# A change to a kernel

A Trainium2 kernel in raw Bass. Each change is traced through the code before it is run; then its result is given, and at the end why.

## The inputs

From the reference program:

~~~python
kernel_name = 'mk_xattn_ffn_d4_seqx_r8_6072d8'
~~~

The reference program's inputs, by name, type and shape:

~~~text
x: float32 [4, 512, 128]
ctx_1024: float32 [4, 32, 128]
mask_B_ik0: int32 [4]
mask_Bx1xSxS2_bk1: bool [4, 1, 512, 32]
L0_xattn_Wq: float32 [128, 512]
L0_xattn_Wk: float32 [128, 512]
L0_xattn_Wv: float32 [128, 512]
L0_xattn_Wo: float32 [512, 128]
L0_xattn_bo: float32 [128]
L0_ffn_gate_w: float32 [8, 128]
L0_ffn_gate_b: float32 [8]
L0_ffn_expert_bias: float32 [8]
L0_ffn_w1: float32 [8, 128, 512]
L0_ffn_b1: float32 [8, 512]
L0_ffn_w2: float32 [8, 512, 128]
L0_ffn_b2: float32 [8, 128]
L1_xattn_Wq: float32 [128, 128]
L1_xattn_Wk: float32 [128, 128]
L1_xattn_Wv: float32 [128, 128]
L1_xattn_Wo: float32 [128, 128]
L1_ffn_gate: float32 [128, 16]
L1_ffn_W1: float32 [16, 128, 256]
L1_ffn_b1: float32 [16, 256]
L1_ffn_W2: float32 [16, 256, 128]
L1_ffn_b2: float32 [16, 128]
L2_xattn_Wq: float32 [128, 128]
L2_xattn_bq: float32 [128]
L2_xattn_Wk: float32 [128, 128]
L2_xattn_bk: float32 [128]
L2_xattn_Wv: float32 [128, 128]
L2_xattn_bv: float32 [128]
L2_xattn_Wo: float32 [128, 128]
L2_xattn_bo: float32 [128]
L2_ffn_fast_b: float32 [16, 16]
L2_ffn_w_fc: float32 [512, 128]
L2_ffn_w_proj: float32 [128, 512]
L2_ffn_u: float32 [512, 16]
L2_ffn_v: float32 [16, 128]
L2_ffn_gate: float32 []
L3_xattn_Wq: float32 [128, 128]
L3_xattn_Wk: float32 [128, 128]
L3_xattn_Wv: float32 [128, 128]
L3_xattn_Wo: float32 [128, 128]
L3_ffn_signatures_raw: float32 [64, 128]
L3_ffn_knot_values: float32 [8]
L3_ffn_temperature: float32 [1]
L3_ffn_compress_w1: float32 [128, 32]
L3_ffn_compress_b1: float32 [32]
L3_ffn_compress_w2: float32 [32, 2]
L3_ffn_compress_b2: float32 [2]
L3_ffn_spline_w1: float32 [64, 2, 16]
L3_ffn_spline_b1: float32 [64, 16]
L3_ffn_spline_w2: float32 [64, 16, 1]
L3_ffn_spline_b2: float32 [64, 1]
L3_ffn_directions: float32 [64, 128]
L3_ffn_norm_gamma: float32 [128]
L3_ffn_norm_beta: float32 [128]
L3_ffn_output_scale: float32 [1]
~~~

## The kernel

This version passes the check below. Parts that the changes do not touch are left out, as marked.

~~~python
from contextlib import ExitStack
import concourse.bass as bass
from concourse import mybir
F32 = mybir.dt.float32
F32R = mybir.dt.float32r
U8 = mybir.dt.uint8
I32 = mybir.dt.int32
ALU = mybir.AluOpType
ACT = mybir.ActivationFunctionType
AX_X = mybir.AxisListType.X
P = 128
B, S, D = 4, 512, 128
W = S // P
SK = 32
H0, DH0, KW = 8, 64, 8
H, DH = 16, 8
# ... lines 17 to 20 left out
MOE = {1: (8, 4), 3: (16, 2)}
# ... lines 22 to 30 left out
SLOT_TILES = {l: T * TOPK[l] + MOE[l][0] - 1 for l in MOE}
# ... lines 32 to 37 left out
EARLY = {1: 4, 3: 12}
# ... lines 39 to 51 left out
def build(nc, A, out):
    ctx = ExitStack()
    with ctx:
# ... lines 55 to 61 left out
        bank = [ctx.enter_context(nc.psum_tensor(f"bank{i}", [P, 512], F32)) for i in range(8)]
        xT_ps, s_ps, e_ps, o_ps, y_ps = bank[0], bank[2:4], bank[4:6], [bank[6], bank[1]], bank[7]
# ... lines 64 to 66 left out
        mask16 = sb("mask16", H)
# ... lines 68 to 103 left out
        aB = {2: sb("aB2", B * 512), 4: VW0, 6: sb("aB6", B * 512)}
# ... lines 105 to 109 left out
        mx = sb("mx", 2 * H)
# ... lines 111 to 113 left out
        rs = sb("rs", 2 * H)
        on = sb("on", S)
        oT = sb("oT", S)
        xnT_all = sb("xnT_all", B * S)
# ... lines 118 to 189 left out
        sc7 = aB[4][:, 0:T * (NT + COMP)]
# ... lines 191 to 229 left out
        s_aB = sem("s_aB")
# ... lines 231 to 236 left out
        s_s = sem("s_s")
# ... lines 238 to 272 left out
        s_gat = [sem(f"s_gat{i}") for i in range(max(UNDER_WAY.values()))]
        s_yp = [sem(f"s_yp{r}") for r in range(PLACES)]
        s_scat = [sem(f"s_scat{b}") for b in range(B)]
        s_xs = [sem(f"s_xs{r}") for r in range(PLACES)]
        s_xt = sem("s_xt")
        s_xc = sem("s_xc")
        s_wc = sem("s_wc")
        s_hh = sem("s_hh")
        s_hr = sem("s_hr")
        s_my = sem("s_my")
        s_yb = sem("s_yb")
        s_ys = [sem(f"s_ys{r}") for r in range(PLACES)]
        s_gad = sem("s_gad")
        s_sum = sem("s_sum")
        s_h5, s_r5, s_q5 = sem("s_h5"), sem("s_r5"), sem("s_q5")
        s_sc, s_h7, s_hg7, s_cb7, s_th7 = (sem(n) for n in (
            "s_sc", "s_h7", "s_hg7", "s_cb7", "s_th7"))
        s_sg, s_ex, s_oh, s_ohP, s_ohT, s_tb, s_par, s_pw7, s_o7, s_op7 = (sem(n) for n in (
            "s_sg", "s_ex", "s_oh", "s_ohP", "s_ohT", "s_tb", "s_par", "s_pw7", "s_o7", "s_op7"))
        s_xb = sem("s_xb")
        s_ev = sem("s_ev")
        s_n7 = sem("s_n7")
        s_out = sem("s_out")
        def tile_of(buf, i, n=P):
            return buf[:, i * n:(i + 1) * n]
        def kept_of(l, b):
# ... lines 299 to 304 stand in the diff
            return bank[6][:, 0:(W + 1) * MOE[1][0]] if l == 1 else bank[0][:, 128:128 + (W + 1) * MOE[3][0]]
        def list_no(l):
            return 0 if l == 1 else 2
        def early_bank(l):
            return bank[7] if l == 1 else bank[3]
        def own_store(s):
            return s in SHARE
        def known_at(l, s):
            k = EARLY[l] + s - FROM[l]
            return (k,) if EARLY[l] <= k < SLOT_TILES[l] else ()
        def stored(l, s):
            u = s % PLACES
            if l == 3 and own_store(s):
                return s_yp[u], 16 * own_stores(u, s)
            return s_ys[u], 16 * (placed_by(l, u, s + 1) - (own_stores(u, s) if l == 3 else 0))
        def own_stores(u, s):
            return sum(own_store(k) for k in range(u, s + 1, PLACES))
        def placed_by(l, u, s):
            done = {1: 0, 3: len(range(u, SLOT_TILES[1], PLACES))}[l]
            return done + len(range(u, s, PLACES))
        res_before = {0: 0, 2: 4, 4: 8, 5: 12, 6: 16}
        att_before = {2: 0, 4: 4, 6: 8}
        moe_before = {1: 0, 3: 4}
        tile_before = {1: 0, 3: SLOT_TILES[1]}
        def placed(n):
            return s_scat[n % PLACED], 16 * (W + n // PLACED + 1)
# ... lines 331 to 511 left out
        def _(pool):
# ... lines 513 to 599 left out
            for b in range(B):
                nc.gpsimd.tensor_tensor(kB2[:, b * 512:(b + 1) * 512].rearrange("p (h j) -> p h j", h=H),
                                        kT[:, b * SK:(b + 1) * SK].unsqueeze(1).to_broadcast([P, H, SK]),
                                        mask16[:, :].unsqueeze(2).to_broadcast([P, H, SK]), ALU.mult).then_inc(s_kB, 1)
# ... lines 604 to 647 left out
            def subtract(t):
# ... lines 649 to 652 left out
                nc.gpsimd.tensor_tensor(tile_of(e_sb, t % 2, 512).rearrange("p (h j) -> p h j", h=H),
                                        tile_of(s_sb, t % 2, 512).rearrange("p (h j) -> p h j", h=H),
                                        mx[:, (t % 2) * H:(t % 2 + 1) * H].unsqueeze(2).to_broadcast([P, H, SK]), ALU.subtract).then_inc(s_sub, 1)
# ... lines 656 to 710 left out
        def _(dve):
# ... lines 712 to 740 left out
            def masked_keys(l):
                dve.wait_ge(s_kT, AL.index(l) + 1)
# ... lines 743 to 746 left out
            def masked_values(l):
                dve.wait_ge(s_v, AL.index(l) + 1)
                vb = vB[l][:, :].rearrange("p (t c) -> p t c", c=VC)
                v.tensor_tensor(vb[:, :, 0:HC * DH].rearrange("p t (h d) -> p t h d", h=HC),
                                bank[VALUES[l]][:, :].rearrange("p (t h d) -> p t h d", h=HC, d=DH),
                                mask4[:, :].unsqueeze(1).unsqueeze(3).to_broadcast([P, B * 4, HC, DH]), ALU.mult)
                if l == 4:
                    v.tensor_tensor(bo4[:, :], bo4[:, :], bank[2][:, 256:256 + D], ALU.add)
                v.tensor_copy(vb[:, :, HC * DH:VC], mask4[:, :].unsqueeze(1).to_broadcast([P, B * 4, HC])).then_inc(s_vB, 1)
# ... lines 756 to 773 left out
            def prepare5(stage):
                if stage == 0:
                    dve.wait_ge(s_c5, loads["s_c5"])
                    scale_of(wfc, 0, 4)
                elif stage == 1:
                    ternary(wfc, 0, 4)
                elif stage == 2:
                    dve.wait_ge(s_p5, 1)
                    v.tensor_copy(wfcT[:, :], bank[0][:, :])
                    scale_of(wpj, 0, 1)
                elif stage == 3:
                    ternary(wpj, 0, 1)
                elif stage == 4:
                    dve.wait_ge(s_p5, 2)
                    v.tensor_copy(wpjT[:, :], bank[1][:, :]).then_inc(s_v5, 1)
                    dve.wait_ge(s_p5, 3)
                    v.tensor_copy(t1[:, :], bank[0][0:16, 0:P]).then_inc(s_v5, 1)
                else:
                    dve.wait_ge(s_p5, 4)
                    v.scalar_tensor_tensor(wfcT[:, :], bank[1][:, :], gate5[:, 0:1], wfcT[:, :], ALU.mult, ALU.add).then_inc(s_v5, 1)
            def prepare7(stage):
                if stage == 1:
                    prepare7_clusters()
                    return
                dve.wait_ge(s_c7, loads["s_c7"])
                v.tensor_scalar(sgq[:, 0:NT], raw[:, :], 0.3, None, ALU.is_gt)
                v.tensor_scalar(sgq[:, NT:2 * NT], raw[:, :], -0.3, None, ALU.is_lt)
                dve.drain()
                v.tensor_tensor(sgq[:, 0:NT], sgq[:, 0:NT], sgq[:, NT:2 * NT], ALU.subtract)
                dve.drain()
                v.tensor_tensor(sgq[:, 0:NT], sgq[:, 0:NT], raw[:, :], ALU.subtract)
                dve.drain()
                sigs = rhs7[:, CL:CL + NT]
                v.tensor_tensor(sigs, raw[:, :], sgq[:, 0:NT], ALU.add)
                dve.drain()
# ... lines 809 to 827 left out
            def w_scores(b):
                s = s_ps[b % 2][:, 0:256].rearrange("p (g j) -> p g j", j=KW)
# ... lines 830 to 858 left out
            def gating(l, b):
                E = MOE[l][0]
                w_ = [P, W, E]
                def tiles(buf):
                    return buf[:, 0:W * E].rearrange("p (w e) -> p w e", w=W)
                if l == 1:
                    dve.wait_ge(s_g, b + 1)
                    dve.wait_ge(s_rstd, norm_no(1, b) + 1)
                    if b == 0:
                        dve.wait_ge(s_c0, loads["s_c0"])
                        dve.wait_ge(s_bo8, 2)
                    v.tensor_tensor(tiles(gv), tiles(bank[1]), of_norm(rstd, 1, b).unsqueeze(2).to_broadcast(w_), ALU.mult).then_inc(s_gr, 1)
                    dve.drain()
                    v.tensor_tensor(tiles(gv), tiles(gv), gbe[:, :].unsqueeze(1).to_broadcast(w_), ALU.add)
                    dve.drain()
                    first_largest(tiles(gsel), tiles(gv), E, W).then_inc(s_sel, 1)
                    return
                dve.wait_ge(s_g, B + b + 1)
                for w in range(W):
                    t = b * W + w
                    v.max(tile_of(top, t, 8), xT_ps[:, w * E:(w + 1) * E])
                dve.drain()
                for w in range(W):
                    t = b * W + w
                    v.max_index(tile_of(top_i, w, 8), tile_of(top, t, 8), xT_ps[:, w * E:(w + 1) * E])
                dve.drain()
                v.tensor_copy(top_f[:, :], top_i[:, :])
                dve.drain()
                ranked = top_f[:, :].rearrange("p (w k) -> p k w", w=W)[:, 0:3]
                chosen = choice[:, :].rearrange("p (k w e) -> p k w e", k=3, w=W)
                each = [P, 3, W, E]
                v.tensor_tensor(chosen, iota[:, :].unsqueeze(1).unsqueeze(1).to_broadcast(each), ranked.unsqueeze(3).to_broadcast(each), ALU.is_equal)
                dve.drain()
                v.tensor_reduce(gsel[:, 0:W * E], choice[:, :].rearrange("p (k n) -> p n k", k=3), AX_X, ALU.add).then_inc(s_sel, 1)
            def route(l, b):
                E = MOE[l][0]
                K, n = TOPK[l], W * E
                dve.wait_ge(s_rank, (b + 1) if l == 1 else B + b + 1)
                placed = ranks_at(l)
                picks = gsel if l == 1 else choice
                v.tensor_tensor(slot_at[:, 0:n].rearrange("p (w e) -> p w e", w=W), placed[:, 0:n].rearrange("p (w e) -> p w e", w=W),
                                kept_of(l, b - 1).unsqueeze(1).to_broadcast([P, W, E]), ALU.add)
                v.tensor_tensor(kept_of(l, b), kept_of(l, b - 1), placed[:, n:n + E], ALU.add).then_inc(s_rk, 1)
                dve.drain()
                if l == 1 and b == 3:
                    v.tensor_scalar(zero_at[0:1, :], kept_of(l, 3)[0:1, :], 1.0, None, ALU.add).then_inc(s_za, 1)
                v.tensor_tensor(slot_k[:, 0:K * n].rearrange("p (k n) -> p k n", k=K), picks[:, 0:K * n].rearrange("p (k n) -> p k n", k=K),
                                slot_at[:, 0:n].unsqueeze(1).to_broadcast([P, K, n]), ALU.mult)
                dve.drain()
                v.tensor_reduce(slot_f[:, 0:K * W], slot_k[:, 0:K * n].rearrange("p (t e) -> p t e", e=E), AX_X, ALU.add)
                dve.drain()
                v.tensor_copy(slots[:, :].rearrange("p (k t) -> p k t", k=3)[:, 0:K, b * W:(b + 1) * W],
                              slot_f[:, 0:K * W].rearrange("p (k w) -> p k w", k=K)).then_inc(s_slot, 1)
            def early_list(l, stage):
                E, M, NS, Z = MOE[l][0], EARLY[l], SLOT_TILES[l], SLOT_TILES[3]
# ... lines 914 to 935 left out
                else:
                    dve.wait_ge(s_lr, no + 1)
                    v.tensor_scalar(filled[0:E, Z - NS:Z], at[0:E, 320:320 + NS], float(P), None, ALU.mult)
                    v.tensor_copy(at_list[l][:, 0:M], at[0:1, 256:256 + M])
                    v.tensor_copy(es_late[l][:, LAG:LAG + M], at[0:1, 272:272 + M]).then_inc(s_es, 1)
            def tile_list(l, stage):
                E, NS, Q, M = MOE[l][0], SLOT_TILES[l], segs[l], EARLY[l]
                no, Z = list_no(l), SLOT_TILES[3]
                if stage == 0:
                    n = B * NS
# ... lines 946 to 948 left out
                    v.scalar_tensor_tensor(filled[0:E, Z:Z + n].rearrange("p (b n) -> p b n", b=B), rounded[0:E, 0:n].rearrange("p (b n) -> p b n", b=B), ROUND,
                                           filled[0:E, Z - NS:Z].unsqueeze(1).to_broadcast([E, B, NS]), ALU.subtract, ALU.max)
                    dve.drain()
                    v.tensor_tensor(lens[0:E, 0:n], filled[0:E, Z:Z + n], filled[0:E, Z - NS:Z - NS + n], ALU.subtract).then_inc(s_ln, 1)
                elif stage == 1:
                    found = list_bank(l)[0:NS, 256:256 + 3 * Q + 2]
                    dve.wait_ge(s_le, no + 2)
                    v.tensor_scalar(reach[l][0:NS, 1:Q + 1], found[:, 0:Q], number[0:NS, 0:1], None, ALU.is_le)
                    dve.drain()
                    v.tensor_tensor(one_seg[0:NS, 0:Q + 1], reach[l][0:NS, 0:Q + 1], reach[l][0:NS, 1:Q + 2], ALU.subtract)
                    dve.drain()
                    both = picked[0:NS, 0:2 * (Q + 1)].rearrange("p (i q) -> p i q", i=2)
                    v.tensor_tensor(both, one_seg[0:NS, 0:Q + 1].unsqueeze(1).to_broadcast([NS, 2, Q + 1]),
                                    found[:, Q:3 * Q + 2].rearrange("p (i q) -> p i q", i=2), ALU.mult)
                    dve.drain()
                    v.tensor_reduce(of_f[0:NS, 0:2], both, AX_X, ALU.add).then_inc(s_lo, 1)
                else:
                    dve.wait_ge(s_lr, no + 2)
                    v.tensor_copy(at_list[l][:, M:NS], list_bank(l)[0:1, M:NS])
                    v.tensor_copy(es_late[l][:, LAG + M:LAG + NS], list_bank(l)[0:1, 64 + M:64 + NS]).then_inc(s_es, 1)
# ... lines 969 to 1016 left out
            masked_values(2)
# ... lines 1018 to 1031 left out
            w_scores(1)
            fold_bias(0)
            w_probs(0)
            w_scores(2)
            fold_bias(1)
            w_probs(1)
            add_w(0)
            w_scores(3)
            fold_bias(2)
            w_probs(2)
            add_w(1)
            gating(1, 0)
            fold_bias(3)
            w_probs(3)
            add_w(2)
            route(1, 0)
            gating(1, 1)
            add_w(3)
            route(1, 1)
            gating(1, 2)
            route(1, 2)
            early_list(1, 0)
            gating(1, 3)
            early_list(1, 1)
            early_list(1, 2)
            route(1, 3)
# ... lines 1058 to 1064 stand in the diff
                    v.tensor_tensor(s[0:SK], s[0:SK], cap4[0:SK, :].unsqueeze(1).to_broadcast([SK, H, SK]), ALU.min)
                    dve.drain()
                if l == 6:
                    if t >= 2:
                        dve.wait_ge(s_sub, g - 1)
                    kept = tile_of(s_sb, t % 2, 512).rearrange("p (h j) -> p h j", h=H)
                    v.tensor_tensor(kept, s, cap6[:, t * SK:(t + 1) * SK].unsqueeze(1).to_broadcast([P, H, SK]), ALU.min).then_inc(s_cs, 1)
                    dve.drain()
                    v.tensor_reduce(m, kept, AX_X, ALU.max).then_inc(s_mx, 1)
                    return
                v.tensor_reduce(m, s, AX_X, ALU.max)
                dve.drain()
                if t >= 2:
                    dve.wait_ge(s_e, g - 1)
                v.tensor_tensor(tile_of(e_sb, t % 2, 512).rearrange("p (h j) -> p h j", h=H), s,
                                m.unsqueeze(2).to_broadcast([P, H, SK]), ALU.subtract).then_inc(s_sub, 1)
            def normalise(l, p):
                g = att_before[l] * W + 2 * p
                o = o_ps[p % 2][:, 0:8 * VC].rearrange("p (c v) -> p c v", c=8)
                r = rs[:, :].rearrange("p (c h) -> p c h", c=8)
                dve.wait_ge(s_o, g + 2)
                v.reciprocal(r, o[:, :, HC * DH:VC])
                dve.drain()
                if p % 2 == 0 and p:
                    dve.wait_ge(s_oP, att_before[l] + p // 2)
                v.tensor_tensor(tile_of(on, p % 2, 2 * P).rearrange("p (c h d) -> p c h d", c=8, h=HC),
                                o[:, :, 0:HC * DH].rearrange("p c (h d) -> p c h d", h=HC),
                                r.unsqueeze(3).to_broadcast([P, 8, HC, DH]), ALU.mult).then_inc(s_on, 1)
            def period(l, t):
                if 0 <= t + 1 < T:
                    max_sub(l, t + 1)
# ... lines 1096 to 1127 left out
            def moe(l):
# ... lines 1129 to 1131 left out
                    if s >= PLACES:
                        dve.wait_ge(*stored(l, s - PLACES))
                    dve.wait_ge(s_my, s + (tb + 1))
                    v.tensor_tensor(tile_of(ys, s % PLACES), bank[6 + s % 2][:, 0:P], b2all[:, bass.ds(e * P, P)], ALU.add).then_inc(s_yb, 1)
                def weight(s, e):
                    if s >= RING:
                        dve.wait_ge(s_hh, s + (tb + 1 - RING))
                    v.tensor_copy(w1s[l][s % RING], wall[:, bass.ds(e * n, n)]).then_inc(s_wc, 1)
                NS = SLOT_TILES[l]
                if l == 1:
                    dve.wait_ge(s_wall, 32)
                    dve.wait_ge(s_b2l, 16)
                else:
                    dve.wait_ge(s_wall, 64)
                    dve.wait_ge(s_b2l, 32)
                dve.wait_ge(s_es, list_no(l) + 1)
                experts = dict(enumerate(v_loads(es_late[l][0:1, LAG:LAG + EARLY[l]], E)))
                for s in range(NS):
                    experts.pop(s - LAG - 1, None)
                    if s == FROM[l]:
                        dve.wait_ge(s_es, list_no(l) + 2)
                    for k in known_at(l, s):
                        experts[k] = v_loads(es_late[l][0:1, k + LAG:k + LAG + 1], E)[0]
                    weight(s, experts[s])
                    if s >= LAG:
                        add_bias(s - LAG, experts[s - LAG])
# ... lines 1158 to 1163 stand in the diff
                    add_bias(s, experts[s])
                if l == 3:
                    add_experts(3, 1, (2,))
                    stats_of(norm_no(4, 1), 1)
            def v_loads(src, E):
                _, values = nc.values_load_multi_w_load_instructions(src, engines=(mybir.EngineType.DVE,), min_val=0, max_val=E - 1,
                                                                        skip_runtime_bounds_check_because="a minimum on the chip bounds them")
                return values
            def beside(l, s):
# ... lines 1173 to 1183 stand in the diff
                    if s == 7:
                        masked_values(6)
                    if s == 12:
                        dve.wait_ge(s_set, 11)
                        v.copy_predicated(cap6[:, :], mask_u8[:, :], neg3[:, :])
                    if s in (10, 18):
                        gate_weights((s - 10) // 8)
                    if s in (50, 52, 54):
                        add_experts(3, 0, ((s - 50) // 2,))
                    if s == 56:
                        stats_of(norm_no(4, 0), 0)
            moe(1)
# ... lines 1196 to 1218 stand in the diff
            masked_keys(4)
# ... lines 1220 to 1228 stand in the diff
                for c in range(4):
                    r = tile_of(r5, c % 2, S)
                    dve.wait_ge(s_r5, b * 4 + (c + 1))
                    v.tensor_tensor(tile_of(h_sb, (b % 2) * 4 + c, S), r, r, ALU.mult).then_inc(s_q5, 1)
            for t in range(-1, 18):
                period(4, t)
            squares(0)
            squares(1)
            period(4, 20)
            for b in range(2):
                add_y(5, b)
                stats_of(24 + b, b)
                squares(b + 2)
            add_y(5, 2)
            stats_of(26, 2)
            add_y(5, 3)
            def c7_(i):
                return c7[:, i * T * 8:(i + 1) * T * 8]
            def per_tile(i):
                return c7_(i).rearrange("p (w n) -> p w n", w=T)
            n_sc = CL + NT + COMP
            half = T // 2
            def tiles_of(hf):
                return slice(hf * half, (hf + 1) * half)
            def of_half(i, hf):
                return c7_(i)[:, hf * half * 8:(hf + 1) * half * 8]
# ... lines 1255 to 1383 left out
        def _(act):
# ... lines 1385 to 1390 left out
            def all_of(b):
                return tile_of(xnT_all, b, S)
# ... lines 1393 to 1417 left out
            def turned(l, b):
                n = norm_no(l, b)
                act.wait_ge(s_xT, n + 1)
                if l == 4:
                    a.activation(all_of(b), xT_ps[:, :], ACT.Identity, bias=ones[:, 0:1]).then_inc(s_xnT, 1)
                else:
                    a.copy(all_of(b), xT_ps[:, :]).then_inc(s_xnT, 1)
# ... lines 1425 to 1439 left out
            def period(l, t):
                if l == 6 and t == 4:
                    turned(6, 3)
                if t >= 11 and t % W == 3 and t < 11 + T:
                    turned(l + 1, (t - 11) // W)
                if 0 <= t < T:
                    copy(l, t)
                if l == 4 and t - 1 in LATE:
                    turned(4, LATE.index(t - 1) + 1)
# ... lines 1449 to 1452 left out
                if l == 4 and t in LATE:
                    normed(4, LATE.index(t) + 1)
# ... lines 1455 to 1458 left out
            def prepare2(stage):
# ... lines 1460 to 1462 left out
                else:
                    b = stage - 1
                    act.wait_ge(s_a, b + 1)
                    a.copy(aB[2][:, b * 512:(b + 1) * 512], bank[b % 2][:, :]).then_inc(s_aB, 1)
# ... lines 1467 to 1471 left out
            def products(l, parts=range(4)):
                for g in parts:
                    act.wait_ge(s_a, 4 * AL.index(l) + g + 1)
                    a.copy(aB[l][:, :].rearrange("p (b g n) -> p g b n", b=B, g=4)[:, g],
                           bank[PRODUCTS[l][g]][:, :].rearrange("p (b n) -> p b n", b=B)).then_inc(s_aB, 1)
            def moe(l):
                E, C = MOE[l]
                tb = tile_before[l]
                NS = SLOT_TILES[l]
# ... lines 1481 to 1485 left out
                def relu(s, e):
                    u = s % 2
                    act.wait_ge(s_hh, s + (tb + 1))
                    if s >= 2 or tb:
                        act.wait_ge(s_my, s + (tb - 1))
                    for c in range(C):
                        i = a.activation(hT[:, u * 512 + c * P:u * 512 + (c + 1) * P], bank[2 + u][:, c * P:(c + 1) * P],
                                         ACT.Relu, bias=b1[l][:, bass.ds(e * C + c, 1)])
                    i.then_inc(s_hr, 1)
                def experts_of(at, count):
                    _, values = nc.values_load_multi_w_load_instructions(es_late[l][0:1, bass.ds(at, count)], engines=(mybir.EngineType.Activation,), min_val=0, max_val=E - 1,
                                                                         skip_runtime_bounds_check_because="one line of a segment is read for each slot")
                    return values
                act.wait_ge(s_es, list_no(l) + 1)
                experts = dict(enumerate(experts_of(LAG, EARLY[l])))
                for s in range(NS):
                    if s == FROM[l]:
                        act.wait_ge(s_es, list_no(l) + 2)
                    for k in known_at(l, s):
                        experts[k] = experts_of(k + LAG, 1)[0]
                    rows(s)
                    if s >= 1:
                        relu(s - 1, experts.pop(s - 1))
                    if l == 3 and 9 <= s < 13:
                        products(6, (s - 9,))
                    if l == 3 and s == 14:
# ... lines 1512 to 1519 stand in the diff
            first_xT(0)
            act.wait_ge(s_kP, 1)
            a.activation(kT0[:, :], bank[0][:, :], ACT.Copy, scale=DH0 ** -0.5).then_inc(s_k0, 1)
            act.wait_ge(s_aP, 1)
            a0 = A0[:, :].rearrange("p (t h j) -> p h t j", h=H0, j=KW)
            for g in range(2):
                for h in range(4):
                    i = a.copy(a0[:, 2 * h + g], bank[2 + g][:, h * P:(h + 1) * P].rearrange("p (t j) -> p t j", j=KW))
            i.then_inc(s_a0, 1)
            first_xT(1)
            first_xT(2)
            prepare2(0)
            first_xT(3)
            w_exp(0)
            w_exp(1)
            prepare2(1)
            w_copy(0)
            prepare2(2)
            w_exp(2)
            w_copy(1)
            prepare2(3)
            turned(1, 0)
            prepare2(4)
            w_exp(3)
            turned(1, 1)
            w_copy(2)
            normed(1, 0)
            w_copy(3)
            turned(1, 2)
            normed(1, 1)
            turned(1, 3)
            normed(1, 2)
            normed(1, 3)
# ... lines 1553 to 1560 stand in the diff
                    turned(3, (t - 6) // W)
                if 0 <= t < T:
                    copy(2, t)
                if t + 1 < T:
                    exp(2, t + 1)
                if t >= 7 and t % W == 3:
                    normed(3, (t - 7) // W)
            for t in range(-1, 17):
                period2(t)
            keys46()
            period2(17)
            period2(18)
            period2(19)
            products(4)
            moe(3)
            def relu5(b):
                for c in range(4):
                    act.wait_ge(s_h5, b * 4 + (c + 1))
                    if b or c >= 2:
                        act.wait_ge(s_q5, b * 4 + (c - 1))
                    a.activation(tile_of(r5, c % 2, S), bank[2 + c][:, :], ACT.Relu).then_inc(s_r5, 1)
            for t in range(-1, 18):
                period(4, t)
            relu5(0)
            for t in (18, 19):
                period(4, t)
# ... lines 1587 to 1591 left out
            turned(6, 0)
            relu5(3)
            normed(6, 1)
            turned(6, 1)
            normed(6, 2)
            period(6, -1)
            turned(6, 2)
# ... lines 1599 to 1629 left out
            turned(7, 2)
            normed(7, 3)
            turned(7, 3)
# ... lines 1633 to 1658 left out
        def _(pe):
# ... lines 1660 to 1699 left out
            def w_scores(b):
# ... lines 1701 to 1705 left out
                for w in range(W):
                    i = mm(s_ps[b % 2][:, w * 64:(w + 1) * 64], tile_of(xnT_all, b * W + w), A0[:, (b * W + w) * 64:(b * W + w + 1) * 64], start=True, stop=True)
# ... lines 1708 to 1728 left out
            def logits(l, b):
                E = MOE[l][0]
                pe.wait_ge(s_xnT, 4 * l + b + 1)
                if l == 1:
                    pe.wait_ge(s_aB, B)
# ... lines 1734 to 1737 left out
                for w in range(W):
                    i = mm(out_[:, w * E:(w + 1) * E], tile_of(xnT_all, b * W + w), g_, start=True, stop=True)
                i.then_inc(s_g, 1)
            def ranks(l, b):
                E = MOE[l][0]
                out_ = ranks_at(l)
                pe.wait_ge(s_sel, (b + 1) if l == 1 else B + b + 1)
                if b:
                    pe.wait_ge(s_rk, b if l == 1 else B + b)
                elif l == 1:
                    pe.wait_ge(s_c0, loads["s_c0"])
                    pe.wait_ge(s_vw, B)
                mm(out_[:, 0:(W + 1) * E], tri[:, :], gsel[:, 0:(W + 1) * E], start=True, stop=False, skip_group_check=True)
                for t in range(W):
                    i = mm(out_[:, (t + 1) * E:(W + 1) * E].rearrange("p (n e) -> p n e", e=E), ones[:, :],
                           gsel[:, t * E:(t + 1) * E].unsqueeze(1).to_broadcast([P, W - t, E]), start=False, stop=(t == W - 1), skip_group_check=True)
                i.then_inc(s_rank, 1)
            def early_list(l, stage):
                E, M, NS = MOE[l][0], EARLY[l], SLOT_TILES[l]
                no, at = list_no(l), early_bank(l)
                Q = WHOLE * E
# ... lines 1759 to 1772 left out
                else:
# ... lines 1774 to 1776 left out
                    for k in range(WHOLE):
                        i = mm(at[0:E, 320:320 + NS], one_seg[0:M, k * E:(k + 1) * E], ones[0:M, 0:NS], start=(k == 0), stop=(k == WHOLE - 1))
                    i.then_inc(s_lr, 1)
            def tile_list(l, stage):
                E, NS, Q, N = MOE[l][0], SLOT_TILES[l], segs[l], 3 * segs[l] + 2
                no, at, Z = list_no(l), list_bank(l), SLOT_TILES[3]
                if stage == 0:
                    pe.wait_ge(s_es, no + 1)
                    pe.wait_ge(s_rk, B if l == 1 else 2 * B)
                    mm(at[0:E, 0:B * NS], less0[0:1, 0:E], onerow[0:1, 0:B * NS], start=True, stop=False, skip_group_check=True)
                    for b in range(B):
                        m = mm(at[0:E, b * NS:(b + 1) * NS], kept_of(l, b)[0:1, :], onerow[0:1, 0:NS], start=False, stop=(b == B - 1), skip_group_check=True)
                    m.then_inc(s_lc, 1)
                elif stage == 1:
                    pe.wait_ge(s_ln, no + 2)
                    mm(at[0:NS, 256:256 + N], slot_no[0:2, 0:NS], span_at[l][0:2, 0:N], start=True, stop=False, skip_group_check=True)
                    mm(at[0:NS, 256 + Q:256 + 2 * Q], filled[0:E, Z - NS:Z], span_to[l][0:E, 2 * KINDS * Q:], start=False, stop=False, skip_group_check=True)
                    for k in range(KINDS):
                        i = mm(at[0:NS, 256:256 + 2 * Q], lens[0:E, k * NS:(k + 1) * NS], span_to[l][0:E, 2 * k * Q:2 * (k + 1) * Q], start=False, stop=(k == KINDS - 1), skip_group_check=True)
                    i.then_inc(s_le, 1)
                else:
                    pe.wait_ge(s_lo, no + 2)
                    for i in range(2):
                        m = mm(at[0:1, i * 64:i * 64 + NS], of_f[0:NS, i:i + 1], ident[0:NS, 0:NS], start=True, stop=True)
                    m.then_inc(s_lr, 1)
            def turn_x(l, b):
                n = norm_no(l, b)
                src = {1: tile_of(x, b, S), 2: tile_of(x, b, S), 3: tile_of(x, b, S), 7: tile_of(xn7, b, S)}.get(l, xn)
                if l == 1:
                    pe.wait_ge(s_res, b + 2)
                    pe.wait_ge(s_aB, 3)
                elif l == 2:
                    pe.wait_ge(s_gad, b + 1)
                elif l == 3:
                    pe.wait_ge(s_res, res_before[2] + b + 2)
                    if b:
                        pe.wait_ge(s_rk, B + b)
                else:
                    pe.wait_ge(s_xn, rows_no(l, b) + 1)
                pe.wait_ge(s_xnT, n)
                for w in range(W):
                    i = nc.tensor.transpose(tile_of(xT_ps, w), tile_of(src, w), ident[:, :])
                i.then_inc(s_xT, 1)
            def scores(l, t):
                g = att_before[l] * W + t
                if t % W == 0:
                    pe.wait_ge(s_xnT, norm_no(l, t // W) + 1)
                if t >= 2 and l == 6:
# ... lines 1825 to 1831 stand in the diff
                    i = nc.tensor.transpose(tile_of(e_ps[t % 2], c), e_sb[:, (t % 2) * 512 + c * P:(t % 2) * 512 + (c + 1) * P], ident[:, :])
                i.then_inc(s_e, 1)
            def outputs(l, t):
                p, at = t // 2, (t % 2) * 4 * VC
                pe.wait_ge(s_eT, att_before[l] * W + t + 1)
                if p >= 2:
                    pe.wait_ge(s_on, att_before[l] * 2 + p - 1)
                elif l == 6:
                    pe.wait_ge(s_res, res_before[6] + p)
                for c in range(4):
                    i = mm(o_ps[p % 2][:, at + c * VC:at + (c + 1) * VC],
                           eT[:, (t % 2) * 512 + c * P:(t % 2) * 512 + (c + 1) * P],
                           vB[l][:, ((t // W) * 4 + c) * VC:((t // W) * 4 + c + 1) * VC], start=True, stop=True)
                i.then_inc(s_o, 1)
            def o_turn(l, b):
                pe.wait_ge(s_on, att_before[l] * 2 + 2 * b + 2)
                pe.wait_ge(s_res, b + (res_before[l] + 1))
                for w in range(W):
                    i = nc.tensor.transpose(tile_of(y_ps, w), tile_of(on, w), ident[:, :])
                i.then_inc(s_oP, 1)
            def project(l, b):
                pe.wait_ge(s_oT, att_before[l] + b + 1)
                for w in range(W):
                    i = mm(tile_of(y_ps, w), tile_of(oT, w), wo[l][:, :], start=True, stop=True)
                i.then_inc(s_y, 1)
            def period(l, t):
                if 0 <= t + 2 < T:
                    scores(l, t + 2)
# ... lines 1860 to 1863 left out
                if l == 4 and t - 1 in LATE:
                    turn_x(4, LATE.index(t - 1) + 1)
# ... lines 1866 to 1869 left out
                if l == 6 and t == 3:
                    turn_x(6, 3)
                if t >= 10 and t % W == 2 and t < 10 + T:
                    turn_x(l + 1, (t - 10) // W)
            def prepare2(stage):
# ... lines 1875 to 1887 left out
                else:
# ... lines 1889 to 1895 left out
                    else:
                        pe.wait_ge(s_aB, b - 1)
# ... lines 1898 to 1912 left out
            def products(l, parts=range(4)):
                i_l = AL.index(l)
                pe.wait_ge(s_kB, 4 + i_l)
                pe.wait_ge(s_vB, 2 if l == 4 or parts[0] == 0 else 3)
                for g in parts:
                    r = slice(32 * g, 32 * g + 32)
                    if l == 6 and g >= 2:
                        pe.wait_ge(s_aB, 8 + g - 1)
                    mm(bank[PRODUCTS[l][g]][:, :], wq[l][r, :], keys_of(l)[r, :], start=True, stop=True).then_inc(s_a, 1)
            def prepare5(stage):
                if stage < 2:
                    if stage == 0:
                        pe.wait_ge(s_c5, loads["s_c5"])
                        pe.wait_ge(s_aB, 4)
                    pe.wait_ge(s_v5, 1 + stage)
                    for c in range(4):
                        i = nc.tensor.transpose(tile_of(bank[stage], c), tile_of(ab, c), ident[:, :])
                    i.then_inc(s_p5, 1)
                    if stage == 1:
                        mm(bank[0][0:16, 0:P], fbT[:, :], v5[:, :], start=True, stop=True).then_inc(s_p5, 1)
                else:
                    pe.wait_ge(s_v5, 4)
                    mm(bank[1][:, :], t1[:, :], u5T[:, :], start=True, stop=True).then_inc(s_p5, 1)
            def moe(l):
# ... lines 1937 to 1939 left out
                NS = SLOT_TILES[l]
# ... lines 1941 to 1954 left out
                    _, values = nc.values_load_multi_w_load_instructions(es_late[l][0:1, bass.ds(at, count)], engines=(mybir.EngineType.PE,), min_val=0, max_val=E - 1,
                                                                         skip_runtime_bounds_check_because="one line of a segment is read for each slot")
                    return values
                def second(s, e):
                    pe.wait_ge(s_hr, s + (tb + 1))
                    if s >= 2 or tb:
                        pe.wait_ge(s_yb, s + (tb - 1))
                    for c in range(C):
                        y = mm(bank[6 + s % 2][:, 0:P], hT[:, (s % 2) * 512 + c * P:(s % 2) * 512 + (c + 1) * P],
                               wall[:, bass.ds(e * n + (WHALF + c * P), P)], start=(c == 0), stop=(c == C - 1))
                    y.then_inc(s_my, 1)
                pe.wait_ge(s_wall, 32 if l == 1 else 64)
                pe.wait_ge(s_es, list_no(l) + 1)
                experts = dict(enumerate(experts_of(LAG, EARLY[l])))
                if l == 3:
                    pe.wait_ge(s_aB, 8)
                    pe.wait_ge(s_vB, 2)
                for s in range(NS):
                    if s == FROM[l]:
                        pe.wait_ge(s_es, list_no(l) + 2)
                    for k in known_at(l, s):
                        experts[k] = experts_of(k + LAG, 1)[0]
                    turn(s)
                    if s == TURNED[l]:
                        tile_list(l, 2)
                    if s >= 1:
# ... lines 1981 to 1995 stand in the diff
            w_scores(1)
            w_values(0)
            prepare2(1)
            w_turn(0)
            prepare2(2)
            w_scores(2)
            w_values(1)
            w_out(0)
            w_turn(1)
            prepare2(3)
            w_out(1)
            prepare2(4)
            turn_x(1, 0)
            w_scores(3)
            w_values(2)
            logits(1, 0)
            turn_x(1, 1)
            w_turn(2)
            w_out(2)
            w_values(3)
            ranks(1, 0)
            logits(1, 1)
            turn_x(1, 2)
            w_turn(3)
            w_out(3)
            ranks(1, 1)
            logits(1, 2)
            turn_x(1, 3)
            ranks(1, 2)
            early_list(1, 0)
            logits(1, 3)
            early_list(1, 1)
            ranks(1, 3)
            early_list(1, 2)
            tile_list(1, 0)
            tile_list(1, 1)
            moe(1)
            def period2(t):
                if 0 <= t + 2 < T:
                    scores(2, t + 2)
                if t >= 5 and t % W == 1:
# ... lines 2037 to 2056 stand in the diff
            early_list(3, 1)
            o_turn(2, 3)
            early_list(3, 2)
            project(2, 3)
            values(4, (0, 1))
            turn_x(3, 3)
            values(4, (2,))
            logits(3, 3)
            value_bias()
            values(4, (3,))
            ranks(3, 3)
            tile_list(3, 0)
            products(4)
            tile_list(3, 1)
            moe(3)
            def hidden5(b):
                pe.wait_ge(s_xnT, norm_no(5, b) + 1)
                for c in range(4):
                    if b:
                        pe.wait_ge(s_r5, b * 4 + (c - 3))
                    mm(bank[2 + c][:, :], tile_of(wfcT, c), tile_of(xnT_all, b, S), start=True, stop=True).then_inc(s_h5, 1)
            def second5(b):
                pe.wait_ge(s_q5, b * 4 + 4)
                if b < 2:
                    pe.wait_ge(s_on, 4 * B - 1 + b)
                else:
                    pe.wait_ge(s_res, b + res_before[5])
# ... lines 2084 to 2098 left out
            turn_x(6, 0)
            hidden5(3)
            second5(2)
            turn_x(6, 1)
            second5(3)
            pe.wait_ge(s_aB, 12)
# ... lines 2105 to 2107 left out
            turn_x(6, 2)
            def scores7(b):
                n = CL + NT + COMP
                pe.wait_ge(s_xnT, norm_no(7, b) + 1)
                for w in range(W):
                    i = mm(bank[2 + b][:, w * n:(w + 1) * n], tile_of(xnT_all, b * W + w), rhs7[:, :], start=True, stop=True)
# ... lines 2114 to 2134 left out
            turn_x(7, 2)
            scores7(2)
            turn_x(7, 3)
# ... lines 2138 to 2145 left out
def lists(np):
# ... lines 2147 to 2149 left out
    for l in MOE:
        E, K = MOE[l][0], KINDS
        Q = K * E
# ... lines 2153 to 2170 left out
def constants(np):
# ... lines 2172 to 2181 left out
    return {
# ... lines 2183 to 2188 left out
        "mask16": (rows[:, None] // DH == np.arange(H)[None, :]).astype(f),
# ... lines 2190 to 2244 left out
~~~

## The check

Each version is built for the chip and then run in the instruction-level simulator with its race detector on. The run must end, and the outputs must be finite and agree with the reference within bounds. A version can fail by a data race, a semaphore race, a deadlock, NaN or inf, wrong values, a read of memory that it has not written, or a refusal by the build. The simulator fills memory that was never written with NaN and refuses most reads of bytes that still belong to an earlier tile. The race detector takes semaphore waits and drains, with what follows from them, as order. Queue order serves between TensorE's matmuls and transposes, except in the row-tile case below; on another engine it does not order a compute instruction's write after an earlier compute instruction's read, whatever the distance. It also counts as data races, when nothing orders them, two engines on one PSUM bank and 32-partition quadrant, reads included; two matmuls from different row tiles of one tiling mode into one bank and quadrant; and two Pool instructions in which different Q7 cores both read or both write the same 16 partitions, the cores being counted from each operand's start partition. A wait on an engine's compute instruction covers its earlier compute instructions. Most reads of SBUF or PSUM bytes last written under another tensor's name are refused, padding included.

## Change 1, to the kernel above

~~~diff
--- before.py
+++ after.py
@@ -299,6 +299,8 @@
             return base0[:, 0:MOE[l][0]] if b < 0 else base[:, b * 16:b * 16 + MOE[l][0]]
         def one_bank(b):
             return bank[(1, 6)[b % 2]]
+        def s_of(l, t):
+            return bank[1] if l == 2 and t == 0 else s_ps[t % 2]
         def table_bank(w):
             return bank[(2, 3, 0, 7, 4, 5, 1, 6)[w // 2]]
         def ranks_at(l):
@@ -1058,7 +1060,7 @@
             tile_list(1, 0)
             def max_sub(l, t):
                 g = att_before[l] * W + t
-                s = s_ps[t % 2][:, :].rearrange("p (h j) -> p h j", h=H)
+                s = s_of(l, t)[:, :].rearrange("p (h j) -> p h j", h=H)
                 m = mx[:, (t % 2) * H:(t % 2 + 1) * H]
                 dve.wait_ge(s_s, g + 1)
                 if l == 4 and t % W == 0:
@@ -1158,6 +1160,8 @@
                     if s % 2:
                         dve.drain()
                     beside(l, s)
+                    if l == 1 and s == NS - 2:
+                        max_sub(2, 0)
                     if l == 3 and s in (NS - 4, NS - 2):
                         add_experts(3, 1, ((s + 4 - NS) // 2,))
                 for s in range(NS - LAG, NS):
@@ -1173,11 +1177,11 @@
                 if s in LISTED[l]:
                     tile_list(l, 1 + LISTED[l].index(s))
                 if l == 1:
-                    if s in (5, 7, 11, 14, 18, 21):
-                        prepare5((5, 7, 11, 14, 18, 21).index(s))
-                    if s in (16, 19):
-                        prepare7((s - 16) // 3)
-                    if s == 22:
+                    if s in (5, 7, 10, 13, 17, 19):
+                        prepare5((5, 7, 10, 13, 17, 19).index(s))
+                    if s in (15, 18):
+                        prepare7((s - 15) // 3)
+                    if s == 20:
                         add_experts(1, 0)
                         stats_of(norm_no(2, 0), 0)
                 else:
@@ -1196,23 +1200,23 @@
             def period2(t):
                 if t + 1 < T:
                     max_sub(2, t + 1)
-                if t >= 8 and t % W == 0:
-                    route(3, (t - 8) // W)
+                if t >= 6 and t % W == 2:
+                    gating(3, (t - 6) // W)
                 if t == 16:
                     early_list(3, 0)
                 if t >= 2 and t % 2 == 0 and t < T + 2:
                     normalise(2, (t - 2) // 2)
-                if t in (-1, 1, 3):
-                    b = (-1, 1, 3).index(t) + 1
+                if t >= 7 and t % W == 3:
+                    route(3, (t - 7) // W)
+                if t in (0, 2, 3):
+                    b = (0, 2, 3).index(t) + 1
                     add_experts(1, b)
                     stats_of(norm_no(2, b), b)
                 if t >= 5 and t % W == 1:
                     b = (t - 5) // W
                     add_y(2, b)
                     stats_of(norm_no(3, b), b)
-                if t >= 7 and t % W == 3:
-                    gating(3, (t - 7) // W)
-            for t in range(-1, 17):
+            for t in range(17):
                 period2(t)
             early_list(3, 1)
             centre_queries()
@@ -1220,9 +1224,9 @@
             early_list(3, 2)
             masked_keys(6)
             period2(17)
+            period2(18)
+            masked_values(4)
             period2(19)
-            masked_values(4)
-            period2(20)
             tile_list(3, 0)
             moe(3)
             def squares(b):
@@ -1512,8 +1516,11 @@
                         gate_exp()
                 if l == 3:
                     normed(4, 0)
+                if l == 1:
+                    turned(2, 0)
                 relu(NS - 1, experts[NS - 1])
-                turned(l + 1, 0)
+                if l == 3:
+                    turned(4, 0)
             def gate_exp():
                 act.wait_ge(s_gsub, 1)
                 a.activation(gk[:, :], gk[:, :], ACT.Exp).then_inc(s_gexp, 1)
@@ -1553,8 +1560,8 @@
             act.wait_ge(s_cm, loads["s_cm"])
             moe(1)
             def period2(t):
-                if t in (1, 3, 5):
-                    turned(2, (1, 3, 5).index(t) + 1)
+                if t in (1, 4, 5):
+                    turned(2, (1, 4, 5).index(t) + 1)
                 if t >= 5 and t % W == 1:
                     copy_o(2, (t - 5) // W)
                 if t >= 6 and t % W == 2:
@@ -1825,7 +1832,7 @@
                     pe.wait_ge(s_cs, t - 1)
                 elif t >= 2:
                     pe.wait_ge(s_sub, g - 1)
-                mm(s_ps[t % 2][:, :], tile_of(xnT_all, t), aB[l][:, (t // W) * 512:(t // W + 1) * 512], start=True, stop=True).then_inc(s_s, 1)
+                mm(s_of(l, t)[:, :], tile_of(xnT_all, t), aB[l][:, (t // W) * 512:(t // W + 1) * 512], start=True, stop=True).then_inc(s_s, 1)
             def e_turn(l, t):
                 pe.wait_ge(s_exp, att_before[l] * W + t + 1)
                 for c in range(4):
@@ -1981,15 +1988,20 @@
                         hidden(s - 1)
                     if s >= 2:
                         second(s - 2, experts.pop(s - 2))
-                    if l == 1 and s in (7, 14, 18):
-                        prepare5((7, 14, 18).index(s))
+                    if l == 1 and s in (7, 13, 17):
+                        prepare5((7, 13, 17).index(s))
                     if l == 3 and s == 6:
                         values(6, range(B))
                     if l == 3 and 8 <= s < 12:
                         products(6, (s - 8,))
+                if l == 1:
+                    turn_x(2, 0)
                 hidden(NS - 1)
+                if l == 1:
+                    scores(2, 0)
                 second(NS - 2, experts[NS - 2])
-                turn_x(l + 1, 0)
+                if l == 3:
+                    turn_x(4, 0)
                 second(NS - 1, experts[NS - 1])
             prepare2(0)
             w_scores(0)
@@ -2037,20 +2049,21 @@
                     o_turn(2, (t - 5) // W)
                 if t >= 6 and t % W == 2:
                     turn_x(3, (t - 6) // W)
-                if t >= 8 and t % W == 0:
-                    ranks(3, (t - 8) // W)
+                if t == 1:
+                    turn_x(2, 1)
                 if 0 <= t < T:
                     e_turn(2, t)
+                if t >= 7 and t % W == 3:
+                    ranks(3, (t - 7) // W)
                 if 0 <= t - 1 < T:
                     outputs(2, t - 1)
                 if t >= 5 and t % W == 1:
                     project(2, (t - 5) // W)
                 if t >= 6 and t % W == 2:
                     logits(3, (t - 6) // W)
-                if t in (0, 2, 4):
-                    turn_x(2, (0, 2, 4).index(t) + 1)
-            pe.wait_ge(s_aB, 4)
-            for t in range(-2, 17):
+                if t in (3, 4):
+                    turn_x(2, t - 1)
+            for t in range(-1, 17):
                 period2(t)
             early_list(3, 0)
             keys46()
~~~

### Trace

1. Hunks in order.
- `s_of(l, t)`: names `bank[1]` for layer 2, t=0, and `s_ps[t % 2]` (banks 2/3) otherwise.
- DVE `max_sub`: reads `s_of`.
- DVE `moe`: for l=1 at `s == NS - 2`, a new `max_sub(2, 0)` (waits `s_s`, writes `mx` and `e_sb`, increments `s_sub`).
- DVE `beside`: `prepare5` stages go from slots 5,7,11,14,18,21 to 5,7,10,13,17,19. `prepare7` goes from 16,19 to 15,18. `add_experts(1, 0)` with its stats goes from 22 to 20.
- DVE `period2`: gating moves to t=6,10,14,18, route stays ahead of `add_experts` at t=7,11,15,19, `add_experts(1, b)` goes to t=0,2,3, and the range starts at 0. The tail runs 17, 18, `masked_values(4)`, 19.
- ACT `moe`: `turned(2, 0)` now precedes `relu(NS - 1)`, and `turned(4, 0)` stays after it.
- ACT `period2`: `turned(2, b)` at t=1,4,5.
- PE `scores`: writes `s_of`.
- PE `moe`: `prepare5` at 7,13,17. The tail is `turn_x(2, 0)`, `hidden(NS-1)`, `scores(2, 0)`, `second(NS-2)`, `second(NS-1)`.
- PE `period2`: `ranks` at t=7,11,15, `turn_x(2, 1)` at t=1, `turn_x(2, 2)` and `turn_x(2, 3)` at t=3,4, range from -1, and the wait `pe.wait_ge(s_aB, 4)` removed.

2. Slot count. `SLOT_TILES` is `T * TOPK[l] + MOE[l][0] - 1`. With T=16 tiles and 8 experts, top-1 gives 16+7=23, which agrees with the old trigger `s == 22` as the last slot. The line for `TOPK` is left out, so below NS=23 serves as an example. The argument uses only NS-1 and NS-2.

3. `prepare5` handshake. DVE stage 1 at s=7 feeds PE stage 0 at s=7 (`s_v5` 1). PE's `s_p5` 1 feeds DVE stage 2 at s=10. DVE stage 3 at s=13 feeds PE stage 1 at s=13, whose increments 2 and 3 feed DVE stage 4 at s=17. Its `s_v5` 3 and 4 feed PE stage 2 at s=17, and `s_p5` 4 feeds DVE stage 5 at s=19. Each producer sits at the same slot as its consumer or at an earlier one. PE at iteration 17 has already issued `second(15)`. Whether DVE's `add_bias(17 - LAG)` is covered by that depends on LAG, whose line is left out. The alignment at 17/17 leaves the same slot distance as 18/18 did, so no new dependence across slots arises here.

4. Is `bank[1]` free for `scores(2, 0)`? The last earlier reader printed is DVE `prepare5` stage 5, `v.scalar_tensor_tensor(wfcT[:, :], bank[1][:, :], ...)`, at s=19. `scores(2, 0)` waits `pe.wait_ge(s_xnT, norm_no(l, t // W) + 1)`. That comes from ACT `turned(2, 0)`, which waits `s_xT` from PE `turn_x(2, 0)`, which waits `s_gad` 1. The `s_gad` producer is in left-out lines. If it is the DVE's `add_experts(1, 0)` at s=20, the chain covers stage 5, as a wait on an engine's compute instruction covers its earlier compute instructions. That would order the bank. The later user is `outputs(2, 2)`, into `o_ps[1]`, which is the same `bank[1]`. It needs `s_eT` 3, far behind `s_sub` 1, so the DVE reads of t=0 are done.

5. PE and DVE around the new `max_sub(2, 0)`. DVE order in the last slots:
- s=21: `weight(21, ...)`, `add_bias(21 - LAG, ...)`, `dve.drain()`, `beside(1, 21)`, then `max_sub(2, 0)`.
- s=22: `weight(22, ...)`, `add_bias(22 - LAG, ...)`, `beside`.

`max_sub(2, 0)` has g = `att_before[2] * W + 0` = 0 and executes `dve.wait_ge(s_s, g + 1)`, so it waits for `s_s` ≥ 1. The increment is `.then_inc(s_s, 1)` on the matmul in `scores`. With g counted from 0, the first layer-2 score is what carries the semaphore to 1.

6. Where does PE issue that matmul? After its slot loop: `turn_x(2, 0)`, `hidden(NS - 1)` = `hidden(22)`, then `scores(2, 0)`. PE is in program order, so `hidden(22)` must get past its own waits first. What does `hidden(22)` need? Its body is in left-out lines. DVE `weight(s, e)` writes `w1s[l][s % RING]`, increments `s_wc`, and for s ≥ RING waits `dve.wait_ge(s_hh, s + (tb + 1 - RING))`, that is, until `hidden(s - RING)` has finished. This pins `hidden(s)` as the reader of `w1s[l][s % RING]` written by `weight(s)`. For s=22 that copy is the 23rd `s_wc` increment, and `hidden(22)` needs it.

7. Could `weight(22)` have been issued before `max_sub(2, 0)`? The loop calls `weight(s, experts[s])` once per s, with no lookahead: LAG delays only `add_bias`. `weight(22)` therefore stands in DVE's queue behind the wait of s=21. VectorE is strict FIFO by the Trainium skill's TensorE page, and the wait is the sequencer's own. The cycle is:
- DVE waits for `s_s` ≥ 1.
- `s_s` 1 needs PE `scores(2, 0)`, behind `hidden(22)`.
- `hidden(22)` needs the 23rd `s_wc`, from DVE `weight(22)`.
- `weight(22)` is behind the DVE wait.

8. Is there another source for either edge? `s_s` has no other printed incrementer, and an earlier one would break the `g + 1` numbering. If `hidden` did not wait on `s_wc`, it would race with the weight copies in some slots, which the passing version does not. Neither edge can be dropped, and no data or timing changes it.

9. Does execution reach that point? Slots 0 to 20 pair as before. `add_experts(1, 0)` at s=20 depends on gathers issued in left-out code. If those are not available by slot 20, the result is an earlier stop of the same kind. No race is shown before it.

10. Remaining places, briefly. The removed `pe.wait_ge(s_aB, 4)` guarded the `aB2` copies. `logits(1, b)` already does `pe.wait_ge(s_aB, B)` with B=4, earlier on PE, so it is covered. On ACT, `turned(2, 0)` before `relu(22)` waits `s_xT` from `turn_x(2, 0)`, which precedes `hidden(22)`, so that pair makes no cycle. Rank pairing in `period2` keeps PE `ranks(3, b)` after `gating(3, b)` one period earlier, and DVE `route(3, b)` at t=7 after PE `ranks` at t=7.

11. Weighing. The bank reuse is plausibly ordered. The cycle at slot NS-2 is independent of schedule and of data, and stops the kernel at the end of `moe(1)`, before any layer-2 result. Forecast: DVE hangs on `s_s` while PE hangs in `hidden(NS - 1)` on the weight copy.

Verdict before the run: it deadlocks (chance of passing: 3 in 100).

### Result

The version deadlocked.

~~~text
DeadlockException: Deadlock detected!
simulate(): machine quiescent with 7 timeline(s) still parked — deadlock:
  Core 0: PE waits for DVE, DVE waits for PE.
  Core 0: PE is stuck at I-13413 (FusedRegOps, just before kernel.py:1970): s_yb (Sem223) is 18 and must be >= 19. DVE I-3121 (TensorTensor, kernel.py:1137) would add 1, but comes 7 instructions after I-3108, where DVE is stuck; 67 more instructions would add to it.
  Core 0: DVE is stuck at I-3108 (TensorReduce, kernel.py:1077): s_s (Sem153) is 0 and must be >= 1. PE I-9748 (Matmult, kernel.py:1835) would add 1, but comes 18 instructions after I-13413, where PE is stuck; 47 more instructions would add to it.
  Core 0: ACT is stuck at I-6537 (TensorCopy, kernel.py:1428): s_xT (Sem138) is 8 and must be >= 9. PE I-9739 (Matmult, kernel.py:1825) would add 1, but comes 12 instructions after I-13413, where PE is stuck; 23 more instructions would add to it.
  Core 0: SP is stuck at I-467 (DMACopy, kernel.py:466): s_yb (Sem223) is 18 and must be >= 19. DVE I-3121 (TensorTensor, kernel.py:1137) would add 1, but comes 7 instructions after I-3108, where DVE is stuck; 67 more instructions would add to it.
  Core 0: PL is stuck at I-1398 (EventSemaphore, just before kernel.py:574): s_ys2 (Sem226) is 32 and must be >= 48. SP I-467 (DMACopy, kernel.py:466) would add 16, but SP is stuck at it; 5 more instructions would add to it.
~~~

## Trying a fix

The message has DVE in `max_sub(2, 0)`, waiting for `s_s` 1, and PE before `second(20, ...)`, waiting for `s_yb` 19 with 18 counted. The DVE wait is the one of steps 5 to 7, but PE stops earlier than `hidden(NS - 1)`. In its last slot, 22, PE calls `second(s - 2)`, whose wait is `s + (tb - 1)` = 19. The nineteenth increment is `add_bias(18)`. Slot 21 of DVE ended with the eighteenth, so this one comes in slot 22, behind `max_sub`. `weight(22)` is behind it too. The line `s == NS - 2` set this off. A repair that keeps PE's order has to put both ahead of the wait. `NS - 1` does so and keeps the scores inside the expert loop, before the tail's `add_bias` calls.

~~~diff
--- before.py
+++ after.py
@@ -1161,5 +1161,5 @@
                         dve.drain()
                     beside(l, s)
-                    if l == 1 and s == NS - 2:
+                    if l == 1 and s == NS - 1:
                         max_sub(2, 0)
                     if l == 3 and s in (NS - 4, NS - 2):
~~~

With `weight(22)` and `add_bias(18)` issued first, PE can pass `second(20)`, the turn and `hidden(22)` and reach `scores(2, 0)`. What DVE still holds back, `add_bias(19)` onward, is first needed by `second(21)`, after the scores. The new risk is a second fault hidden so far: the reuse of `bank[1]`, or the moved gating and ranks in `period2`, which rest partly on left-out lines. The printed counts pair up, so a pass is likely. Chance of passing: 82 in 100.

The patched version passed the check.

The run confirms that moving the one wait behind `weight(22)` and `add_bias(18)` ends the deadlock, a cure in the simulator; the patched version was not run on a chip. The call comes one slot later, and the tail's `add_bias` calls still stand behind its wait. The cause's "keeps the scores inside the expert loop" is false: `max_sub(2, 0)` stays in DVE's loop, while `scores(2, 0)` follows PE's loop. No hunk was tested alone.

## Why change 1 failed

The rule comes from the code: a wait blocks all that follows it in its own stream, so no increment that the other engine needs on its way to the awaited instruction may stand behind it. Before the change `max_sub(2, 0)` ran in `period2(-1)`, after `moe(1)` had issued every weight copy and bias add. A chip would hang too, since the Trainium skill's page on debugging hangs lists unsatisfiable semaphore waits as a cause (not run).

The trace in hindsight. Steps 5 and 6 decided it: DVE waits for `s_s` at slot `NS - 2`, while PE reaches `scores(2, 0)` only after its loop.

The first return edge was missed. Step 11, "PE hangs in `hidden(NS - 1)` on the weight copy", is false: PE parks in its last loop iteration, before `second(20)`. Step 5 listed `add_bias(22 - LAG, ...)` behind the wait, but no step asked which `second` needed it.

The `s_wc` edge of steps 6 to 8 rests on the left-out body of `hidden`. It would be a later block, which the failing run did not reach. The patched version clears it too, as `weight(NS - 1)` now precedes the wait.

The message settles NS = 23 (step 2): the `s_yb` increments are 18 + 1 + 67 = 86, which is 23 + 63. With 18 done after slot 21, LAG is 4. It also ends the doubt of step 9, as no earlier stop occurred. Step 4's `s_gad` chain rested on left-out lines; the patched version keeps that bank reuse and passes.

To carry over. When a consumer's wait is moved into a software-pipelined loop, list every increment that its engine still owes behind that wait, lagged ones included, and check each against every wait the producer engine passes before the awaited instruction, from its current iteration on, whether it needs the increment directly or through a third engine.
